# A change to a kernel

A Trainium2 kernel in raw Bass. Each change is traced through the code before it is run; then its result is given, and at the end why.

## The inputs

The reference program's inputs, by name, type and shape:

~~~text
x: float32 [16, 64, 256]
ctx_768: float32 [16, 1024, 192]
L0_xattn_Wq: float32 [256, 256]
L0_xattn_bq: float32 [256]
L0_xattn_Wk: float32 [256, 192]
L0_xattn_bk: float32 [256]
L0_xattn_Wv: float32 [256, 192]
L0_xattn_bv: float32 [256]
L0_attn_w_qkv: float32 [256, 768]
L0_attn_ln_w: float32 [256]
L0_attn_w_proj: float32 [256, 256]
L0_ffn_gate_w: float32 [8, 256]
L0_ffn_w1: float32 [8, 256, 704]
L0_ffn_w2: float32 [8, 704, 256]
L0_ffn_w3: float32 [8, 256, 704]
L0_ffn_sw1: float32 [256, 384]
L0_ffn_sw2: float32 [384, 256]
L0_ffn_sw3: float32 [256, 384]
L1_xattn_Wq: float32 [256, 256]
L1_xattn_bq: float32 [256]
L1_xattn_Wkv: float32 [512, 192]
L1_xattn_bkv: float32 [512]
L1_xattn_Wo: float32 [256, 256]
L1_xattn_bo: float32 [256]
L1_attn_attention_mask: int32 [4, 512]
L1_attn_ln_attn_g: float32 [256]
L1_attn_ln_attn_b: float32 [256]
L1_attn_Wq: float32 [256, 256]
L1_attn_bq: float32 [256]
L1_attn_Wk: float32 [256, 256]
L1_attn_bk: float32 [256]
L1_attn_Wv: float32 [256, 256]
L1_attn_bv: float32 [256]
L1_attn_ln_conv_g: float32 [256]
L1_attn_ln_conv_b: float32 [256]
L1_attn_conv_w: float32 [256, 64, 4]
L1_attn_conv_b: float32 [256]
L1_attn_ln_boom_g: float32 [256]
L1_attn_ln_boom_b: float32 [256]
L1_attn_Wb: float32 [1024, 256]
L1_attn_bb: float32 [1024]
L1_attn_Wu: float32 [256, 1024]
L1_attn_bu: float32 [256]
L1_ffn_router_W: float32 [256, 8]
L1_ffn_router_b: float32 [8]
L1_ffn_W1: float32 [8, 256, 1024]
L1_ffn_b1: float32 [8, 1024]
L1_ffn_W2: float32 [8, 1024, 256]
L1_ffn_b2: float32 [8, 256]
L2_xattn_Wq: float32 [256, 512]
L2_xattn_Wk: float32 [192, 512]
L2_xattn_Wv: float32 [192, 512]
L2_xattn_Wo: float32 [512, 256]
L2_xattn_bo: float32 [256]
L2_attn_theta_log: float32 [128]
L2_attn_nu_log: float32 [128]
L2_attn_gamma_log: float32 [128]
L2_attn_B_re: float32 [128, 256]
L2_attn_B_im: float32 [128, 256]
L2_attn_C_re: float32 [256, 128]
L2_attn_C_im: float32 [256, 128]
L2_attn_D: float32 [256]
L2_ffn_Wg: float32 [256, 8]
L2_ffn_bg: float32 [8]
L2_ffn_W1: float32 [8, 256, 1024]
L2_ffn_W2: float32 [8, 256, 1024]
L2_ffn_W3: float32 [8, 1024, 256]
L3_xattn_Wq: float32 [256, 512]
L3_xattn_Wk: float32 [192, 512]
L3_xattn_Wv: float32 [192, 512]
L3_xattn_Wo: float32 [512, 256]
L3_xattn_bo: float32 [256]
L3_attn_in_proj_w: float32 [256, 1024]
L3_attn_conv_w: float32 [512, 1, 3]
L3_attn_conv_b: float32 [512]
L3_attn_x_proj_w: float32 [512, 544]
L3_attn_dt_proj_w: float32 [512, 512]
L3_attn_dt_proj_b: float32 [512]
L3_attn_out_proj_w: float32 [512, 256]
L3_attn_A_log: float32 [512, 16]
L3_attn_D_param: float32 [512]
L3_ffn_k0: bool [512, 1024]
L3_ffn_k1: bool [1024, 1024]
L3_ffn_k2: bool [1024, 256]
L3_ffn_s0: float32 []
L3_ffn_s1: float32 []
L3_ffn_s2: float32 []
~~~

## The kernel

This version passes the check below. Parts that the changes do not touch are left out, as marked.

~~~python
import concourse.bass as bass
from concourse import mybir
from contextlib import ExitStack
F32 = mybir.dt.float32
F32R = mybir.dt.float32r
U8 = mybir.dt.uint8
I32 = mybir.dt.int32
ALU = mybir.AluOpType
ACT = mybir.ActivationFunctionType
AX = mybir.AxisListType
P = 128
B, S, D = 16, 64, 256
T = B * S
NT = T // P
DC = D // P
SK, CC = 1024, 192
C1 = CC - P
KT = SK // P
HALF = 512
HT = NT // 2
# ... lines 21 to 23 left out
class Chip:
# ... lines 25 to 57 left out
    def load_far(self, sync, loads):
        for to, source in loads:
            sync.dma_start(to, source).then_inc(self.far, 16)
        self.far_loads += len(loads)
    def wait_far(self, eng):
        if self.far_loads:
            eng.wait_ge(self.far, 16 * self.far_loads)
class Stage:
    def __init__(self, chip):
        self.chip, self.nc = chip, chip.nc
# ... lines 68 to 77 left out
    def sbuf(self, *shape, dtype=F32):
        self.chip.names = n = self.chip.names + 1
        return self.stack.enter_context(self.nc.sbuf_tensor(f"buf{n}", list(shape), dtype))
    def psum(self, *shape):
        self.chip.names = n = self.chip.names + 1
        return self.stack.enter_context(self.nc.psum_tensor(f"acc{n}", list(shape), F32))
    def sems(self, n):
        return [self.mine.pop() for _ in range(n)]
# ... lines 86 to 95 left out
    def __init__(self, eng, sem, base=0):
        self.eng, self.sem, self.base, self.n = eng, sem, base, 0
# ... lines 98 to 101 left out
class Statistics:
    def __init__(self, chip, st, src, twice=False, ahead=False):
        self.src, self.twice, self.n, self.ahead = src, twice, chip.norm, ahead
        self.measured, self.rooted = st.sems(2)
        self.raw = st.sbuf(P, NT, 6)
    def tile(self, dve, j):
        n = self.n
        if self.ahead and j == NT - 1:
            return
        dve.bn_stats(self.raw[:, j, :], self.src[:, j, :]).then_inc(self.measured, 1)
        dve.wait_ge(self.measured, 2 * j + 1)
        dve.bn_aggr(n.mv[:, j, :], self.raw[:, j, :]).then_inc(self.measured, 1)
    def close(self, dve):
        if self.ahead:
            return
        n, c = self.n, Chain(dve, self.measured, 2 * NT)
        dve.wait_ge(self.rooted, 1)
        c.link(dve.reciprocal(n.rstd[:, :], n.std[:, :]))
        if self.twice:
            c.link(dve.tensor_tensor(n.var[:, :], n.mv[:, :, 1], n.rstd[:, :], ALU.mult))
            c.link(dve.tensor_tensor(n.var[:, :], n.var[:, :], n.rstd[:, :], ALU.mult))
        c.link(dve.scalar_tensor_tensor(out=n.shift[:, :], in0=n.mv[:, :, 0], scalar=-1.0, in1=n.rstd[:, :],
                                        op0=ALU.mult, op1=ALU.mult))
        if self.twice:
            dve.wait_ge(self.rooted, 2)
            c.link(dve.reciprocal(n.rstd2[:, :], n.std[:, :]))
            c.link(dve.tensor_tensor(n.rstd2[:, :], n.rstd2[:, :], n.rstd[:, :], ALU.mult))
            c.link(dve.scalar_tensor_tensor(out=n.shift2[:, :], in0=n.mv[:, :, 0], scalar=-1.0, in1=n.rstd2[:, :],
                                            op0=ALU.mult, op1=ALU.mult))
    def root(self, act):
        n = self.n
        if self.ahead:
            act.wait_ge(self.measured, 2)
            act.activation(n.std[:, 0:1], n.mv[:, 0, 1:2], ACT.Sqrt, bias=n.eps[:, 0:1])
            return
        act.wait_ge(self.measured, 2 * NT)
        act.activation(n.std[:, :], n.mv[:, :, 1], ACT.Sqrt, bias=n.eps[:, 0:1]).then_inc(self.rooted, 1)
        if self.twice:
            act.wait_ge(self.measured, 2 * NT + 3)
            act.activation(n.std[:, :], n.var[:, :], ACT.Sqrt, bias=n.eps[:, 0:1]).then_inc(self.rooted, 1)
class Ahead:
    def __init__(self, chip, st, statistics, keep, tiles):
        self.chip, self.statistics, self.keep, self.tiles = chip, statistics, keep, tiles
        self.links = 0
        self.rooted, self.inverted, self.normed, self.turned = st.sems(4)
        chip.normed_tiles = tiles
# ... lines 148 to 159 left out
    def root(self, act, j):
        n = self.chip.norm
        act.wait_ge(self.statistics.measured, 2 * j + 2)
        act.activation(n.std[:, j:j + 1], n.mv[:, j, 1:2], ACT.Sqrt, bias=n.eps[:, 0:1]).then_inc(self.rooted, 1)
# ... lines 164 to 179 left out
    def copy(self, act, acc, dst, gain=None):
# ... lines 181 to 186 left out
class FirstHalf:
    def __init__(self, chip, st, statistics, keep, dst, banks):
        self.chip, self.statistics, self.keep, self.dst, self.banks = chip, statistics, keep, dst, banks
        self.scaled, self.by_act, self.by_dve, self.turned = st.sems(4)
        chip.normed_tiles = HT
# ... lines 192 to 211 left out
    def on_scalar(self, act, meanwhile=None):
        n, src = self.chip.norm, self.statistics.src
        def root(x):
            at = slice(2 * x, 2 * x + 2)
            act.wait_ge(self.statistics.measured, 4 * x + 4)
            act.activation(n.std[:, at], n.mv[:, at, 1], ACT.Sqrt, bias=n.eps[:, 0:1]).then_inc(self.statistics.rooted, 1)
# ... lines 218 to 239 left out
        self.chip, self.landed = chip, landed
    def one_tile(self, dve, c, X, j):
        chip, n = self.chip, self.chip.norm
# ... lines 243 to 270 left out
class StepWeights:
    def __init__(self, chip, sb, w):
        C = 4
        self.x_part, self.dt = sb(P, C, HALF), sb(P, C, HALF)
        self.loads = [(self.x_part[:, :, :], w["L3_attn_x_proj_wT"]), (self.dt[:, :, :], w["L3_attn_dt_proj_w"])]
        self.filled, self.copied, self.kept = chip.step_filled, chip.step_copied, chip.step_kept
    def products(self, pe, banks, units):
        C = 4
# ... lines 279 to 291 left out
class FirstKeys:
    UNITS = 6
# ... lines 294 to 338 left out
def idle_products(chip, pe, acc, n):
    for _ in range(n):
        pe.matmul(acc[:, 0:D], chip.ident[:, :], chip.zeros[:, :], start=True, stop=True)
# ... lines 342 to 347 left out
        self.first, self.both, self.dve_copied, self.act_copied = first, both, dve_copied, act_copied
# ... lines 349 to 357 left out
def normed_jobs(chip, src, keep, dst, ident, jobs, loads=(), gain=None, twice=False, sets=(), setup=None, early=None,
# ... lines 359 to 362 left out
    first, chip.normed_tiles = chip.normed_tiles, 0
    late, chip.late = chip.late, None
# ... lines 365 to 367 left out
        by_scalar, by_vector, both, nbanks = LATE_BY_SCALAR, LATE_BY_VECTOR, True, nbanks + DC
    elif first:
        by_scalar, by_vector = (), tuple(range(first, NT))
    with Stage(chip) as st:
# ... lines 372 to 377 left out
        statistics = Statistics(chip, st, stats, ahead=ahead is not None) if stats is not None else None
# ... lines 379 to 395 left out
        work = own(st, turned, banks, features, act_steps, statistics, next_norm) if own is not None else {}
# ... lines 397 to 405 left out
        def source(c, h):
            acc = turned[c][h][:, :]
# ... lines 408 to 547 left out
def matmul_jobs(chip, jobs, loads, setup=None, nbanks=6, then=None, stats=None, twice=False, ahead=(), also=None, first=None,
                between=None):
# ... lines 550 to 559 left out
        statistics = Statistics(chip, st, stats, twice=twice) if stats is not None else None
# ... lines 561 to 631 left out
def copy_out(dst):
    def write(eng, acc):
        return eng.copy(dst, acc) if is_scalar_engine(eng) else eng.tensor_copy(dst, acc)
# ... lines 635 to 637 left out
def halves(h):
    return slice(h * HALF, (h + 1) * HALF)
# ... lines 640 to 644 left out
        self.chip = chip
# ... lines 646 to 654 left out
        chip, par = self.chip, self.par
# ... lines 656 to 700 left out
def lru(chip, X, xn, xnT, ident, w, front, ahead):
# ... lines 702 to 704 left out
    with ExitStack() as es:
# ... lines 706 to 716 left out
        def recurrence(st, turned, banks, features, act_steps, statistics, next_norm):
            driven, steps, turned_back, read_out, added = st.sems(5)
# ... lines 719 to 797 left out
def buffers(chip, es):
    def sb(*shape, dtype=F32):
        chip.names = n = chip.names + 1
        return es.enter_context(chip.nc.sbuf_tensor(f"buf{n}", list(shape), dtype))
    return sb
def tile(j):
    return slice(j * P, (j + 1) * P)
# ... lines 805 to 807 left out
def binary_mlp(chip, X, xn, xnT, ident, w, front, ahead):
# ... lines 809 to 811 left out
    with ExitStack() as es:
# ... lines 813 to 926 left out
        work = {}
# ... lines 928 to 941 left out
def conv_pool_mlp(chip, X, xn, xnT, ident, w, front, ahead):
# ... lines 943 to 946 left out
    with ExitStack() as es:
# ... lines 948 to 953 left out
        with ExitStack() as inner:
# ... lines 955 to 961 left out
            def convolved(st, turned, banks, features, act_steps, statistics, next_norm):
                biased, filled, summed = st.sems(3)
# ... lines 964 to 993 left out
        def pooled(st, turned, banks, features, act_steps, statistics, next_norm):
# ... lines 995 to 998 left out
            projected, evicted, queries_pooled, keyed, keys_pooled, valued, added = st.sems(7)
# ... lines 1000 to 1081 left out
        work = {}
        normed_jobs(chip, H, xn, aT, ident, [], gain=gains[:, 1], stats=H, ahead=xn, own=pooled,
                    then={"act": lambda act, done: work["act"](act)})
        g = sb(P, FC, T)
        jobs = []
        for h in range(2):
            for m in range(FC):
                def write(eng, acc, m=m, h=h):
                    return eng.activation(g[:, m, halves(h)], acc, ACT.Gelu, bias=bb[:, m:m + 1])
# ... lines 1091 to 1094 left out
        normed_jobs(chip, H, xn, aT, ident, jobs, gain=gains[:, 2], rest_at=2, own=add_bias)
        jobs = []
        for j in range(NT):
            def write(eng, acc, j=j):
                if j == 0:
                    eng.wait_ge(chip.last_bias_added, 1)
                eng.tensor_tensor(X[:, j, :], X[:, j, :], H[:, j, :], ALU.add).then_inc(chip.folded, 1)
                eng.wait_ge(chip.folded, j + 1)
                return eng.tensor_tensor(X[:, j, :], X[:, j, :], acc, ALU.add)
            jobs.append(([(g[:, k, tile(j)], Wu[:, k, :]) for k in range(FC)], (P, D), "dve", write))
        matmul_jobs(chip, jobs, [], stats=X, ahead=ahead)
E = 8
def peeled(eng, n, first=1, last=0):
# ... lines 1108 to 1114 left out
def gate_products(chip, X, xn, xnT, ident, gate, gate_bias, logits, loads):
    jobs = []
    for j in range(NT):
        def write(eng, acc, j=j):
            if gate_bias is None:
                return eng.tensor_copy(logits[:, j, :], acc)
            return eng.tensor_tensor(logits[:, j, :], acc, gate_bias, ALU.add)
        jobs.append((j // 4, [(xnT[:, k, tile(j)], gate[:, k, :]) for k in range(DC)], (P, E), "dve", write))
    normed_jobs(chip, X, xn, xnT, ident, jobs, loads=loads, both=True, then={"dve": lambda dve, done: chip.wait_far(dve)})
# ... lines 1124 to 1128 left out
        self.both = self.all_by_expert[:, :, :].rearrange("p e j -> p j e")
# ... lines 1130 to 1197 left out
def routed_experts(chip, X, xn, xnT, ident, logits, K, tables, width, gated, loads_of, ahead, shared=None, step=None, first_kv=None):
# ... lines 1199 to 1205 left out
    with ExitStack() as es:
# ... lines 1207 to 1239 left out
        with Stage(chip) as st:
# ... lines 1241 to 1259 left out
            steps, ranked, numbered, placed, tabled, shifted, exp_done = st.sems(7)
# ... lines 1261 to 1585 left out
SHARED = 384
def shared_and_routed_front(chip, w):
    gate, s1, s3, s2 = front_views(chip, (DC, E), (DC, SHARED), (DC, SHARED), (SHARED // P, D))
    return (gate, s1, s3, s2), [(gate[:, :, :], w["gate_w"]), (s1[:, :, :], w["sw1"]), (s3[:, :, :], w["sw3"]),
                                (s2[:, :, :], w["sw2"])]
def shared_and_routed(chip, X, xn, xnT, ident, w, front, ahead):
    HID = 704
    gate, s1, s3, s2 = front
# ... lines 1594 to 1607 left out
        routed_experts(chip, X, xn, xnT, ident, logits, 2, tables, HID, True, loads_of, ahead, (s1, s3, s2, hid_s), first_kv=chip.first_kv)
def top1_experts_front(chip, w):
    gate, gb = front_views(chip, (DC, E), (E,))
    return (gate, gb), [(gate[:, :, :], w["router_W"]), (gb, w["router_b"].rearrange("o e -> (o e)").partition_broadcast(P))]
def top1_experts(chip, X, xn, xnT, ident, w, front, ahead):
    gate, gb = front
# ... lines 1614 to 1624 left out
        routed_experts(chip, X, xn, xnT, ident, logits, 1, tables, 1024, False, loads_of, ahead, step=chip.step_parts)
def capacity_experts_front(chip, w):
    gate, gb = front_views(chip, (DC, E), (E,))
# ... lines 1628 to 1631 left out
        self.chip, self.w = chip, w
# ... lines 1633 to 1639 left out
def capacity_experts(chip, X, xn, xnT, ident, w, front, ahead):
# ... lines 1641 to 1648 left out
    with ExitStack() as es:
        sb = buffers(chip, es)
        gate, gb = front
# ... lines 1652 to 1913 left out
def one_head_xattn(chip, X, xn, xnT, ident, w, front, ahead):
    nc = chip.nc
    PAIRS, RING = NT, 4
    with ExitStack() as es:
# ... lines 1918 to 1942 left out
        jobs = []
        for h in range(2):
            for n, dst in enumerate((q0, q1)):
                def write(eng, acc, n=n, to=dst[:, halves(h)]):
                    if is_scalar_engine(eng):
                        return eng.activation(to, acc, ACT.Identity, bias=weights.bias[:, n:n + 1])
                    return eng.tensor_scalar(to, acc, weights.bias[:, n:n + 1], None, ALU.add)
# ... lines 1950 to 1960 left out
        with Stage(chip) as st:
# ... lines 1962 to 1970 left out
            acc_y = st.psum(P, HALF)
# ... lines 1972 to 1989 left out
            def _(pe):
# ... lines 1991 to 2037 left out
                for i in range(PAIRS + 3):
                    if i < PAIRS:
                        scores(i)
                    if i == PAIRS + 2:
                        pe.wait_ge(exp_done, PAIRS - 1)
# ... lines 2043 to 2058 left out
            def _(act):
                chip.phases.sines(act)
                def exponent(p):
# ... lines 2062 to 2064 left out
                    act.activation(probs[p % 2][:, :], acc_s[p % 2][:, :], ACT.Exp, bias=shift[:, p:p + 1],
                                   accum_out=total[:, p:p + 1]).then_inc(exp_done, 1)
# ... lines 2067 to 2081 left out
            def _(dve):
                def largest(p):
# ... lines 2084 to 2087 left out
                    dve.scalar_tensor_tensor(out=shift[:, v], in0=negmax[:, v], scalar=of_bias[:, v], in1=of_bias[:, v],
                                             op0=ALU.subtract, op1=ALU.add).then_inc(shift_ready, 1)
# ... lines 2090 to 2102 left out
                def add(p):
                    dve.wait_ge(y_filled, p + 1)
                    dve.tensor_tensor(X[:, p, :], X[:, p, :], acc_y[:, 0:D], ALU.add).then_inc(added, 1)
                    dve.wait_ge(added, p + 1)
                    statistics.tile(dve, p)
                dve.memset(m1[C1:C1 + 1, :], 1.0).then_inc(ones_ready, 1)
                for i in range(PAIRS + 3):
# ... lines 2110 to 2115 left out
                    if 2 <= i <= PAIRS + 1:
                        dve.wait_ge(exp_done, i - 1)
# ... lines 2118 to 2121 left out
        self.chip = chip
# ... lines 2123 to 2155 left out
def load_tokens(chip, X, ident, w, load_first, load_later, weights):
    with Stage(chip) as st:
        spread, filled, phases_in = st.sems(3)
        acc_whole, acc_rest = st.psum(P, DC, 2 * P), st.psum(P, HALF)
        acc_row, acc_bias = acc_rest[:, 0:D], acc_rest[:, D:D + DC + 1]
        zeroed, eps_set, ident_in = st.sems(3)
        x_in = st.sems(4)
        spare = st.psum(P, HALF)
        statistics = Statistics(chip, st, X)
# ... lines 2165 to 2207 left out
def attend_eight(chip, X, xn, xnT, q0, q1, Wv0, Wv1, Wo, bias, first, w, ident, ahead):
# ... lines 2209 to 2213 left out
    with Stage(chip) as st:
# ... lines 2215 to 2225 left out
        acc_y = acc_v[:, 0:2, :].rearrange("p i t -> p (i t)")
        spare = acc_v.rearrange("p i t -> p (i t)")
        keys_in, ctx_in = st.sems(2), st.sems(2)
        (scored, part_most, most_ready, most_turned, top_ready, top_spread, spread_copied, shifted, exp_done, adding,
         partial_ready, summed, inverse_ready, mixed, mixed_copied, values_filled, values_ready, y_filled, added,
         biased, ones_ready) = st.sems(21)
        statistics = Statistics(chip, st, X, ahead=True)
# ... lines 2233 to 2254 left out
        def _(pool):
# ... lines 2256 to 2258 left out
            for p in range(PAIRS):
                t = probsT[p % 2]
                for n in range(2):
                    pool.wait_ge(exp_done, 2 * p + n + 1)
# ... lines 2263 to 2267 left out
                if p >= 2:
                    pool.wait_ge(summed, p - 1)
# ... lines 2270 to 2276 left out
        def _(pe):
# ... lines 2278 to 2307 left out
            def mix_wide(p, following):
# ... lines 2309 to 2315 left out
                for n in range(KT):
                    if n % 4 == 0:
                        pe.wait_ge(exp_done, 2 * p + n // 4 + 1)
# ... lines 2319 to 2331 left out
            def add_up(p):
# ... lines 2333 to 2343 left out
                ins.then_inc(summed, 1)
            def project_values(g):
                pe.wait_ge(mixed_copied, 4 * g + 4)
                if g:
                    pe.wait_ge(added, g)
# ... lines 2349 to 2356 left out
            def project_out(g):
                pe.wait_ge(values_ready, g + 1)
                for i in range(HEADS // 2):
                    ins = pe.matmul(acc_y, values[:, i, :], Wo[:, i, :], start=(i == 0), stop=(i == HEADS // 2 - 1))
                ins.then_inc(y_filled, 1)
# ... lines 2362 to 2387 left out
        def _(act):
# ... lines 2389 to 2393 left out
            def exponent(p, n):
                t = probsT[p % 2][:, 4 * n:4 * n + 4, :]
                act.wait_ge(shifted, 2 * p + n + 1)
                act.activation(t, t, ACT.Exp).then_inc(exp_done, 1)
# ... lines 2398 to 2420 left out
        def _(dve):
# ... lines 2422 to 2439 left out
            def invert(g, x):
                at = slice(x * S, x * S + S)
                dve.wait_ge(summed, 4 * g + 2 * x + 2)
# ... lines 2443 to 2447 left out
            def add(g):
# ... lines 2449 to 2451 left out
                dve.tensor_tensor(X[:, g, :], X[:, g, :], acc_y, ALU.add).then_inc(added, 1)
                dve.wait_ge(added, g + 1)
# ... lines 2454 to 2470 left out
def eight_head_xattn(chip, X, xn, xnT, ident, w, Wq, ahead):
    HEADS, DH = 8, 64
    INNER = HEADS * DH
    MC = INNER // P
    with ExitStack() as es:
        sb = buffers(chip, es)
        q0, q1 = sb(P, B, HEADS, S), sb(P, B, HEADS, S)
        Wv0, Wv1, Wo, bias = sb(P, MC, P), sb(P, MC, P), sb(P, MC, D), sb(P, D)
# ... lines 2479 to 2486 left out
        with ExitStack() as inner:
# ... lines 2488 to 2490 left out
            for h in range(2):
                for m in range(MC):
                    def write(eng, acc, m=m, h=h):
                        dst = qT[:, m, halves(h)]
                        if is_scalar_engine(eng):
                            return eng.activation(dst, acc, ACT.Copy, scale=DH ** -0.5)
                        return eng.tensor_scalar(dst, acc, DH ** -0.5, None, ALU.mult)
# ... lines 2498 to 2500 left out
            for i in range(MC):
                for t, qd in enumerate((q0, q1)):
                    for h in range(2):
                        for e in range(2):
                            at = slice(e * DH, e * DH + DH)
                            def write(eng, acc, qd=qd, n=2 * i + e, h=h):
                                dst = qd[:, 8 * h:8 * h + 8, n, :]
                                src = acc.rearrange("p (b s) -> p b s", s=S)
                                return eng.copy(dst, src) if is_scalar_engine(eng) else eng.tensor_copy(dst, src)
# ... lines 2510 to 2520 left out
def sixteen_head_xattn(chip, X, xn, xnT, ident, w, front, ahead):
    nc = chip.nc
    HEADS, DH = 16, 16
# ... lines 2524 to 2526 left out
    UNITS = 4
    HT = KT // 2
    with ExitStack() as es:
# ... lines 2530 to 2534 left out
        Wo, bias, bv = sb(P, DC, D), sb(P, D), sb(P, DC)
# ... lines 2536 to 2545 left out
        jobs = []
        for h in range(2):
            for m in range(DC):
                def write(eng, acc, m=m, h=h):
                    src = acc.rearrange("p (b s) -> p b s", s=S)
                    for t in range(2):
                        dst = a[:, 8 * h:8 * h + 8, m, t, :]
                        if is_scalar_engine(eng):
                            ins = eng.activation(dst, src, ACT.Identity, bias=shift[:, m, t:t + 1], scale=side[:, t:t + 1])
                        else:
                            ins = eng.tensor_scalar(dst, src, bq[:, m:m + 1], side[:, t:t + 1], ALU.add, ALU.mult)
                    return ins
# ... lines 2558 to 2563 left out
        with Stage(chip) as st:
# ... lines 2565 to 2578 left out
            acc_o, acc_scale, acc_y = acc_oy[:, 0:2 * P], acc_oy[:, 2 * P:4 * P], acc_oy[:, 2 * P:4 * P]
            ctx_in = st.sems(2)
            (scored, max_ready, exp_done, turned, copied_by_dve, copied_by_act, mixed, low_ready, gap_ready, factor_ready,
             part_ready, whole_ready, inverse_ready, weight_ready, spread_ready, spread_turned, scale_ready, scaled_ready,
             both_ready, mixed_ready, y_filled, added, kv_filled, kv_ready, biased) = st.sems(25)
# ... lines 2584 to 2601 left out
            def _(pool):
# ... lines 2603 to 2606 left out
                for q in range(QUADS):
                    x = q % 2
                    pool.wait_ge(low_ready, q + 1)
                    pool.tensor_tensor(gap[:, :, :], per_half(low), negmax[:, x, :, :], ALU.subtract).then_inc(gap_ready, 1)
# ... lines 2611 to 2625 left out
            def _(pe):
                def bank_free(n):
                    if n % 2 == 0:
                        pe.wait_ge(exp_done, UNITS * (after_first(n) // 2) + 1)
# ... lines 2630 to 2650 left out
                def scores(s):
# ... lines 2652 to 2656 left out
                    for i in range(UNITS):
                        if s:
                            pe.wait_ge(exp_done, UNITS * (s - 1) + i + 1)
# ... lines 2660 to 2663 left out
                def turn(s, i):
                    pe.wait_ge(exp_done, UNITS * s + i + 1)
# ... lines 2666 to 2674 left out
                def mix(s):
# ... lines 2676 to 2682 left out
                    if s >= 9 and s % 8 == 1:
                        pe.wait_ge(added, s // 8)
# ... lines 2685 to 2722 left out
            def _(act):
                def project_out(n):
                    b, j = n // 2 // PER_BATCH, n // 2 % PER_BATCH
                    act.wait_ge(kv_filled, after_first(n + 1))
                    if n % 2:
                        if j == 0 and b >= 2:
                            act.wait_ge(scored, UNITS * PER_BATCH * (b - 1))
                        act.activation(kT[b % 2][:, j // 2, halves(j % 2)], bank(n), ACT.Identity,
                                       bias=bk[:, j // 2:j // 2 + 1]).then_inc(kv_ready, 1)
                    else:
                        if j == 0 and b >= 3:
                            act.wait_ge(mixed, PER_BATCH * (b - 2))
                        act.copy(v[b % 3][:, 2 * j:2 * j + 2, :], bank(n).rearrange("p (k d) -> p k d", k=2)
                                 ).then_inc(kv_ready, 1)
                def exponent(s, i):
                    x, h = s // 2 % 2, s % 2
                    act.wait_ge(max_ready, UNITS * s + i + 1)
                    if s >= 2:
                        act.wait_ge(turned, UNITS * (s - 2) + i + 1)
                    act.activation(probs[s % 2][:, i, :], acc_s[i][:, :], ACT.Exp, bias=negmax[:, x, h, i:i + 1],
                                   accum_out=total[:, x, h, i:i + 1]).then_inc(exp_done, 1)
# ... lines 2744 to 2748 left out
                def keep_last(s):
                    act.wait_ge(turned, UNITS * s + 4)
# ... lines 2751 to 2753 left out
                for s in range(STEPS + 1):
                    if s < STEPS:
                        for i in range(UNITS):
# ... lines 2757 to 2759 left out
                    if s < MORE:
                        project_out(kv.UNITS + 2 * s)
                        project_out(kv.UNITS + 2 * s + 1)
                    if s:
                        keep_last(s - 1)
                statistics.root(act)
            @block.vector
            def _(dve):
                def largest(s, i):
                    dve.wait_ge(scored, UNITS * s + i + 1)
                    dve.tensor_reduce(negmax[:, s // 2 % 2, s % 2, i:i + 1], acc_s[i][:, :], AX.X, ALU.max, negate=True
                                      ).then_inc(max_ready, 1)
                def lowest(q):
                    x = q % 2
                    dve.wait_ge(max_ready, 2 * UNITS * (q + 1))
# ... lines 2775 to 2777 left out
                def keep(s, i):
                    dve.wait_ge(turned, UNITS * s + i + 1)
# ... lines 2780 to 2799 left out
                def add(g):
# ... lines 2801 to 2803 left out
                    dve.tensor_tensor(X[:, g, :], X[:, g, :], acc_y, ALU.add).then_inc(added, 1)
                    dve.wait_ge(added, g + 1)
                    statistics.tile(dve, g)
                for s in range(STEPS + 3):
                    if s < STEPS:
                        for i in range(UNITS):
# ... lines 2810 to 2823 left out
                statistics.close(dve)
# ... lines 2825 to 2827 left out
def selective_scan(chip, X, xn, xnT, ident, w, front, ahead):
    nc = chip.nc
    CH, NS = 512, 16
    C = CH // P
    with ExitStack() as es:
        sb = buffers(chip, es)
        u, gate, delta = (sb(P, C, T) for _ in range(3))
        brows = sb(P, NT, NS)
        Win, cw, cb = front
        A, Dp, dtb = sb(P, NS, C), sb(P, C), sb(P, C)
        Wo = sb(P, C, D)
# ... lines 2839 to 2841 left out
        Wx, Wdt = (buffers(chip, early)(P, C, n) for n in (2 * NS, CH))
        rows_dram = nc.dram_tensor("state_rows", [NS, T], F32, kind="Internal").ap()
        with ExitStack() as inner:
            ib = buffers(chip, inner)
            up = ib(P, C, B, S + 2)
            jobs = []
            for m0, h in ((0, 0), (0, 1), (C, 0), (C, 1)):
                for m in range(m0, m0 + C):
                    def write(eng, acc, m=m, h=h):
                        if m < C:
                            return eng.tensor_copy(up[:, m, 8 * h:8 * h + 8, 1:S + 1],
                                                   acc.rearrange("p (b s) -> p b s", s=S))
                        return eng.activation(gate[:, m - C, halves(h)], acc, ACT.Silu)
                    jobs.append((h, [(Win[:, k, tile(m)], xnT[:, k, halves(h)]) for k in range(DC)], (P, HALF),
                                 "dve" if m < C else "act", write))
            def convolve(dve, done):
                c = Chain(dve, done["steps"])
                c.link(dve.engine_nop())
                for m in range(C):
# ... lines 2861 to 2865 left out
            def activate(m):
                def work(act, done):
                    act.wait_ge(done["steps"], 3 * m + 4)
                    act.activation(u[:, m, :], delta[:, m, :], ACT.Silu)
                return work
            def activate_last(act, done):
                activate(C - 1)(act, done)
                chip.wait_far(act)
            normed_jobs(chip, X, xn, xnT, ident, jobs,
                        loads=[(A[:, :, :], w["A_log"]), (Dp[:, :], w["D_param"]), (dtb[:, :], w["dt_proj_b"]),
                               (Wx[:, :, :], w["x_rows_w"]), (Wdt[:, :, :], chip.step_weights), (Wo[:, :, :], w["out_proj_w"])],
# ... lines 2877 to 2879 left out
        with ExitStack() as inner:
            ib = buffers(chip, inner)
            bc = ib(2 * NS, T)
            du = ib(P, C, T)
            e, p = ([ib(P, 2, HALF) for _ in range(2)] for _ in range(2))
            with Stage(chip) as st:
# ... lines 2886 to 2889 left out
                (projected, rows_kept, filled, magnitude, exp_done, links, raised, log_done, du_ready, turned, copied,
                 last_copied, rows_turned, rows_ready, rates_ready, kept) = st.sems(16)
# ... lines 2892 to 2898 left out
                def _(sync):
                    st.clear_other_set(sync)
                    sync.wait_ge(rows_kept, 2)
                    sync.dma_start(rows_dram, bc[NS:2 * NS, :]).then_inc(kept, 16)
                    sync.wait_ge(kept, 16)
                @block.tensor
                def _(pe):
                    def project(h):
                        for k in range(C):
                            ins = pe.matmul(acc_x[h][0:2 * NS, :], Wx[:, k, :], u[:, k, halves(h)],
                                            start=(k == 0), stop=(k == C - 1))
                        ins.then_inc(projected, 1)
                    def step(h):
                        for m in range(C):
                            n = h * C + m
                            if n >= 3:
                                pe.wait_ge(exp_done, n - 2)
                            for k in range(C):
                                ins = pe.matmul(acc_z[n % 3][:, :], Wdt[:, k, tile(m)], u[:, k, halves(h)],
                                                start=(k == 0), stop=(k == C - 1))
# ... lines 2919 to 2940 left out
                    pe.wait_ge(exp_done, 2 * C)
                    idle_products(chip, pe, acc_z[0], 10)
# ... lines 2943 to 2945 left out
                def _(act):
                    def keep_rows(h):
                        act.wait_ge(projected, h + 1)
                        act.copy(bc[:, halves(h)], acc_x[h][0:2 * NS, :]).then_inc(rows_kept, 1)
                    def exponents(h):
                        for m in range(C):
                            n, em = h * C + m, e[m // 2][:, m % 2, :]
# ... lines 2953 to 2958 left out
                            act.activation(em, em, ACT.Exp, scale=-1.0).then_inc(exp_done, 1)
# ... lines 2960 to 2991 left out
                def _(dve):
# ... lines 2993 to 2996 left out
                    def raise_by_one(q):
                        em, pm, z, _, _ = part(q)
                        dve.wait_ge(exp_done, q // 2 * C + q % 2 * 2 + 2)
                        chain.link(dve.tensor_scalar(pm, em, 1.0, None, ALU.add))
                        dve.sem_inc(raised, 1)
                        chain.link(dve.scalar_tensor_tensor(out=em, in0=pm, scalar=-1.0, in1=em, op0=ALU.add,
                                                            op1=ALU.subtract))
                        chain.link(dve.scalar_tensor_tensor(out=z, in0=z, scalar=0.0, in1=em, op0=ALU.max, op1=ALU.subtract))
                    def finish(q):
                        em, pm, z, up, dup = part(q)
                        dve.wait_ge(log_done, q + 1)
                        chain.link(dve.tensor_tensor(z, z, dup, ALU.add))
                        dve.tensor_tensor(dup, z, up, ALU.mult).then_inc(du_ready, 1)
                    for h in range(2):
                        for q in (2 * h, 2 * h + 1):
                            raise_by_one(q)
                        for q in (2 * h, 2 * h + 1):
                            finish(q)
                        if h == 0:
                            for x in range(2):
                                dve.memset(decay[x][:, :, 0:1], 0.0)
                            dve.wait_ge(rows_ready, 1)
                            for j in range(NT):
                                dve.tensor_scalar(diag[0][:, j, :], ident[:, :], brows[:, j, 0:1], None, ALU.mult)
                    dve.wait_ge(turned, 4)
                    dve.tensor_copy(turned_to(3), acc_turn[1][:, :, :, :]).then_inc(last_copied, 1)
        early.close()
        ROUNDS, UNITS = C // 2 * NS, C * NS
        with Stage(chip) as st:
            crow = [st.sbuf(P, T) for _ in range(2)]
            QUADS, STATES = UNITS // 4, 8
# ... lines 3028 to 3035 stand in the diff
            def _(sync):
                st.clear_other_set(sync)
                for m in range(ROUNDS):
                    if m >= 2 and m % 2 == 0:
                        sync.wait_ge(read_by_pool, m)
                    elif m >= 2:
# ... lines 3042 to 3047 stand in the diff
                    m, c = n // 2, chunk(n)
                    if m:
                        pe.wait_ge(diag_ready, m)
                    if n >= 2:
                        pe.wait_ge(scanned, n - 1)
                    for j in range(NT):
                        ins = pe.matmul(acc_d[n % 2][:, tile(j)], xn[:, j, tile(c)] if c < DC else xnT[:, c - DC, tile(j)],
                                        diag[m % 2][:, j, :], start=True, stop=True)
                    ins.then_inc(driven, 1)
                def add_up(n):
                    q, y = n // 4, n % 2
                    if n % (2 * NS) < 2 and n >= 2 * NS:
                        pe.wait_ge(kept, y + 1)
                    for h in range(2):
                        ins = pe.matmul(acc_y[y][:, halves(h)], ident[:, :], state[n % STATES][:, halves(h)],
                                        start=(q % (NS // 2) == 0), stop=(q == NS // 2 - 1 or n >= UNITS - 2))
                    ins.then_inc(summed, 1)
                for n in range(UNITS):
                    drive(n)
                    if n >= 5 and n % 4 in (1, 2):
                        first = n - 5
                        pe.wait_ge(paired, first // 4 * 2 + first % 4 + 1)
                        add_up(first)
                for n in range(UNITS - 4, UNITS):
                    if n < UNITS - 2:
                        pe.wait_ge(read_by_pool, 2 * QUADS - 2 + n % 4 + 1)
# ... lines 3074 to 3079 stand in the diff
                    if m >= 2:
                        act.wait_ge(driven, 2 * m - 2)
                    for j in range(NT):
                        ins = act.activation(diag[m % 2][:, j, :], ident[:, :], ACT.Copy, scale=brows[:, j, m % NS:m % NS + 1])
                    ins.then_inc(diag_ready, 1)
                def decays(n):
                    c, s = chunk(n), n // 2 % NS
                    if n >= 2:
                        act.wait_ge(scanned, n - 1)
                    act.activation(decay[n % 2][:, :, 1:S], delta[:, c, :].rearrange("p (b s) -> p b s", s=S)[:, :, 1:S],
                                   ACT.Exp, scale=A[:, s, c:c + 1]).then_inc(exp_done, 1)
                for m in range(ROUNDS):
                    for y in range(2):
                        if m:
# ... lines 3094 to 3099 stand in the diff
                    if n >= 2:
                        dve.wait_ge(exp_done, n - 1)
                    dve.wait_ge(driven, n + 1)
                    p = n - STATES
                    if p >= 0 and p % 4 < 2:
                        dve.wait_ge(summed, p // 4 * 2 + p % 4 + 1)
                    elif p >= 0:
                        dve.wait_ge(paired, p // 4 * 2 + p % 4 - 1)
                    dve.tensor_tensor_scan(state[n % STATES][:, :], decay[n % 2][:, :, :].rearrange("p b s -> p (b s)"),
                                           acc_d[n % 2][:, :], 0.0, ALU.mult, ALU.add).then_inc(scanned, 1)
                def read_out(n):
                    m = n // 2
                    dve.wait_ge(rows_in[1], m // 2 * 16 + 16)
                    dve.wait_ge(scanned, n + 1)
                    dve.tensor_tensor(state[n % STATES][:, :], state[n % STATES][:, :], crow[1][:, :], ALU.mult
                                      ).then_inc(read_by_dve, 1)
                def keep(c, sums):
                    dve.wait_ge(summed, sums)
                    dve.scalar_tensor_tensor(out=u[:, c, :], in0=u[:, c, :], scalar=Dp[:, c:c + 1], in1=acc_y[c % 2][:, :],
                                             op0=ALU.mult, op1=ALU.add).then_inc(kept, 1)
                for n in range(UNITS):
                    scan(n)
                    if n % 4 >= 2:
                        read_out(n)
                    if n in (2 * NS + 1, 2 * NS + 2):
                        keep(n - 2 * NS - 1, NS + n - 2 * NS - 2)
# ... lines 3126 to 3133 stand in the diff
                    pool.wait_ge(kept, c + 1)
                    pool.tensor_tensor(u[:, c, :], u[:, c, :], gate[:, c, :], ALU.mult).then_inc(gated, 1)
                for q in range(QUADS):
                    for y in range(2):
                        now = state[(4 * q + y) % STATES]
                        pool.wait_ge(rows_in[0], q * 16 + 16)
                        pool.wait_ge(scanned, 4 * q + y + 1)
                        pool.tensor_tensor(now[:, :], now[:, :], crow[0][:, :], ALU.mult).then_inc(read_by_pool, 1)
                    if q < QUADS - 1:
                        for y in range(2):
                            now, other = state[(4 * q + y) % STATES], state[(4 * q + 2 + y) % STATES]
                            pool.wait_ge(read_by_pool, 2 * q + y + 1)
                            pool.wait_ge(read_by_dve, 2 * q + y + 1)
                            pool.tensor_tensor(now[:, :], now[:, :], other[:, :], ALU.add).then_inc(paired, 1)
# ... lines 3148 to 3166 stand in the diff
def local_attention(chip, X, xn, xnT, ident, w, W, ahead):
    nc = chip.nc
    DH = 16
    GROUPS = NT
    with ExitStack() as es:
        sb = buffers(chip, es)
        a, kT, v = sb(P, B, DC, 2, 2, S), sb(P, DC, T), sb(P, B, 8, 2 * DH)
        Wp, side, lnw, mask = sb(P, 4, D), sb(P, DC, 4), sb(P, DC), sb(P, 4)
        twice, causal = sb(P, P, dtype=F32R), sb(P, 8, S, dtype=F32R)
        late = []
        with ExitStack() as inner:
            ib = buffers(chip, inner)
            qk = [ib(P, NT, D) for _ in range(2)]
            twice_in, causal_in = ib(P, P), ib(P, 8, S)
            raw, mv, ms, std = ib(P, 2 * NT, 6), ib(P, 2 * NT, 2), ib(P, 2 * NT), ib(P, 2 * NT)
            jobs = []
            for h in range(2):
                for j in range(4 * h, 4 * h + 4):
                    for n in range(2):
                        jobs.append((h, [(xnT[:, k, tile(j)], W[:, k, n * D:(n + 1) * D]) for k in range(DC)], (P, D),
                                     "act", copy_out(qk[n][:, j, :])))
            for b in range(B):
                for n in range(2):
                    c0 = 2 * D + n * P
                    jobs.append((1, [(xnT[:, k, b * S:(b + 1) * S], W[:, k, c0:c0 + P]) for k in range(DC)],
                                 (slice(n * S, n * S + S), P), ("act", "dve")[b // 4 % 2],
                                 lambda eng, acc, b=b, n=n: copy_out(v[n * S:n * S + S, b, :, 0:DH])(
                                     eng, acc.rearrange("p (h d) -> p h d", d=DH))))
            def statistics_of(n):
                def stats(dve, done):
# ... lines 3197 to 3200 left out
                return stats
# ... lines 3202 to 3221 left out
            def root(act, done):
                act.wait_ge(done["steps"], 4 * NT + 2)
                act.activation(std[:, :], ms[:, :], ACT.Sqrt).then_inc(done["act_steps"], 1)
# ... lines 3225 to 3228 left out
            normed_jobs(chip, X, xn, xnT, ident, jobs,
                        loads=[(Wp[:, :, :], w["w_proj"]), (mask[:, :], w["side"]), (lnw[:, :], w["ln_w"]),
                               (twice_in[:, :], w["twice"]), (causal_in[:, :, :], w["causal"])],
                        sets=[(v[:, :, :, DH:2 * DH], 0.0)], own=one_pass_mask, rest_at=3, at={"dve": {2 * NT + 8: scales}, "act": {2 * NT + 16: root}},
                        then={"act": scale_keys})
            for c in range(DC):
                chip.names += 1
                late.append(es.enter_context(nc.psum_tensor(f"acc{chip.names}", [P, HALF], F32)))
# ... lines 3237 to 3277 left out
        with Stage(chip) as st:
# ... lines 3279 to 3285 left out
            acc_y = st.psum(P, HALF)
            spare = acc_s[0].rearrange("p y i s -> p (y i s)")
            (scored, max_ready, shifted, exp_done, summed, inverted, normed, turned, turned_copied, mixed, mixed_copied,
             y_filled, added, late_kept) = st.sems(14)
            statistics = Statistics(chip, st, X)
# ... lines 3291 to 3294 left out
            def _(sync):
# ... lines 3296 to 3307 left out
                chip.load_far(sync, ahead)
                chip.wait_far(sync)
            @block.tensor
            def _(pe):
# ... lines 3312 to 3357 left out
                def output(g):
                    pe.wait_ge(mixed_copied, g + 1)
                    if g:
                        pe.wait_ge(added, g)
                    for i in range(4):
                        ins = pe.matmul(acc_y[:, 0:D], mT[g % 2][:, i, :], Wp[:, i, :], start=(i == 0), stop=(i == 3))
# ... lines 3364 to 3375 left out
                idle_products(chip, pe, spare, 4)
            @block.scalar
            def _(act):
                def exponent(g):
                    act.wait_ge(shifted, g + 1)
                    act.activation(blocks(probs[g % 3]), blocks(probs[g % 3]), ACT.Exp).then_inc(exp_done, 1)
# ... lines 3382 to 3409 left out
                statistics.root(act)
            @block.vector
            def _(dve):
                def shift(g):
# ... lines 3414 to 3420 left out
                    dve.tensor_tensor(t, s, m[:, :].unsqueeze(2).broadcast_to([P, 16, S]), ALU.subtract
                                      ).then_inc(shifted, 1)
                def normalise(g):
                    t, n = blocks(probs[g % 3]), total[g % 2]
                    dve.wait_ge(exp_done, g + 1)
                    dve.tensor_reduce(n[:, :], t, AX.X, ALU.add).then_inc(summed, 1)
                    dve.wait_ge(summed, g + 1)
# ... lines 3428 to 3430 left out
                def add(g):
                    dve.wait_ge(y_filled, g + 1)
                    dve.tensor_tensor(X[:, g, :], X[:, g, :], acc_y[:, 0:D], ALU.add).then_inc(added, 1)
                    dve.wait_ge(added, g + 1)
# ... lines 3435 to 3442 left out
                statistics.close(dve)
def program(nc, w, out, stages):
    chip = Chip(nc)
    with ExitStack() as es:
        X = es.enter_context(nc.sbuf_tensor("x_tokens", [P, NT, D], F32))
# ... lines 3448 to 3451 left out
        chip.sent_rows = nc.dram_tensor("rows_sent", [TILES * P, D], F32, kind="Internal").ap()
        chip.done_rows = nc.dram_tensor("rows_done", [TILES * P, D], F32, kind="Internal").ap()
        slots = E * int(T / E * 1.25)
        chip.slots_sent = nc.dram_tensor("slots_sent", [slots + E * T, D], F32, kind="Internal").ap()
        chip.slots_done = nc.dram_tensor("slots_done", [slots + 1, D], F32, kind="Internal").ap()
        chip.slots_early = nc.dram_tensor("slots_early", [slots - slots // E + 1, D], F32, kind="Internal").ap()
        chip.sent, chip.done = (r.rearrange("(n p) d -> n p d", p=P) for r in (chip.sent_rows, chip.done_rows))
        chip.norm = Norm(buffers(chip, es))
        chip.late_rows = es.enter_context(nc.sbuf_tensor("late_rows", [P, HT, D], F32))
        chip.row_int = es.enter_context(nc.sbuf_tensor("row_int", [P, 2, NT], I32))
        chip.late_scale = es.enter_context(nc.sbuf_tensor("late_scale", [P, HT], F32))
        chip.phases = Phases(chip, buffers(chip, es), w)
        chip.front = es.enter_context(nc.sbuf_tensor("first_weights", [P, FRONT], F32))
# ... lines 3465 to 3468 left out
        chip.first_loads = fronts[0][1]
        chip.ident = ident
        chip.out = out
        chip.step_weights = nc.dram_tensor("step_weights", [P, 4, HALF], F32, kind="Internal").ap()
        for n, s in enumerate(stages):
# ... lines 3474 to 3484 left out
            if s == "L3_attn":
                chip.signs = es.enter_context(nc.sbuf_tensor("first_signs", [P, DC, 1024], F32R))
# ... lines 3487 to 3634 left out
~~~

## The check

Each version is built for the chip and then run in the instruction-level simulator with its race detector on. The run must end, and the outputs must be finite and agree with the reference within bounds. A version can fail by a data race, a semaphore race, a deadlock, NaN or inf, wrong values, a read of memory that it has not written, or a refusal by the build. The simulator fills memory that was never written with NaN and refuses most reads of bytes that still belong to an earlier tile.

## Change 1, to the kernel above

~~~diff
--- before.py
+++ after.py
@@ -3028,8 +3028,13 @@
             state = [st.sbuf(P, T) for _ in range(STATES)]
             acc_d, acc_y = ([st.psum(P, T) for _ in range(2)] for _ in range(2))
             rows_in = st.sems(2)
-            (diag_ready, exp_done, driven, scanned, read_by_pool, read_by_dve, paired, summed, kept, gated) = st.sems(10)
+            (diag_ready, exp_done, driven, scanned, read_by_pool, read_by_dve, paired, summed, kept, gated, last_gated, projected,
+             added) = st.sems(13)
+            statistics = Statistics(chip, st, X)
             block = st.block()
+            EARLY = 4
+            def out(j):
+                return (acc_d + acc_y)[j // 2][:, j % 2 * HALF:j % 2 * HALF + D]
             def chunk(n):
                 return n // (2 * NS) * 2 + n % 2
             @block.sync
@@ -3042,6 +3047,9 @@
                         sync.wait_ge(read_by_dve, m - 1)
                     sync.dma_start(crow[m % 2][:, :], rows_dram[m % NS:m % NS + 1, :].broadcast_to([P, T])
                                    ).then_inc(rows_in[m % 2], 16)
+                    if m == 2:
+                        chip.load_far(sync, ahead)
+                chip.wait_far(sync)
             @block.tensor
             def _(pe):
                 def drive(n):
@@ -3074,6 +3082,23 @@
                     else:
                         pe.wait_ge(read_by_dve, 2 * QUADS - 2 + n % 4 - 1)
                     add_up(n)
+                def project_out(j, c):
+                    return pe.matmul(out(j), u[:, c, tile(j)], Wo[:, c, :], start=(c == 0), stop=(c == C - 1))
+                for j in range(EARLY):
+                    if j % 2 == 0:
+                        pe.wait_ge(scanned, UNITS - 1 + j // 2)
+                    for c in range(2):
+                        if j == 0:
+                            pe.wait_ge(gated, c + 1)
+                        project_out(j, c)
+                pe.wait_ge(gated, C - 1)
+                pe.wait_ge(last_gated, 1)
+                for j in range(NT):
+                    for c in range(2 if j < EARLY else 0, C):
+                        ins = project_out(j, c)
+                    ins.then_inc(projected, 1)
+                pe.wait_ge(added, 1)
+                idle_products(chip, pe, out(0), 4)
             @block.scalar
             def _(act):
                 def diagonals(m):
@@ -3094,6 +3119,7 @@
                             decays(2 * m + y)
                     if m + 1 < ROUNDS:
                         diagonals(m + 1)
+                statistics.root(act)
             @block.vector
             def _(dve):
                 def scan(n):
@@ -3126,8 +3152,18 @@
                 for c in range(2, C):
                     keep(c, 2 * QUADS + c - 1)
                 dve.wait_ge(kept, C)
-                dve.tensor_tensor(u[:, C - 1, :], u[:, C - 1, :], gate[:, C - 1, :], ALU.mult)
-                dve.wait_ge(gated, C - 1)
+                dve.tensor_tensor(u[:, C - 1, :], u[:, C - 1, :], gate[:, C - 1, :], ALU.mult).then_inc(last_gated, 1)
+                k0 = ahead[0][0].bitcast(U8)
+                chip.wait_far(dve)
+                for j in range(NT):
+                    dve.wait_ge(projected, j + 1)
+                    dve.tensor_tensor(X[:, j, :], X[:, j, :], out(j), ALU.add).then_inc(added, 1)
+                    dve.wait_ge(added, j + 1)
+                    statistics.tile(dve, j)
+                    if 1 <= j <= 4:
+                        k, h = (j - 1) % DC, (j - 1) // DC
+                        dve.tensor_tensor(chip.signs[:, k, halves(h)], k0[:, k, halves(h)], k0[:, DC + k, halves(h)], ALU.subtract)
+                statistics.close(dve)
             @block.gpsimd
             def _(pool):
                 def gates(c):
@@ -3148,19 +3184,6 @@
                     if q in (QUADS // 2 + 1, QUADS // 2 + 2):
                         gates(q - QUADS // 2 - 1)
                 gates(2)
-        jobs = []
-        for j in range(NT):
-            def write(eng, acc, j=j):
-                return eng.tensor_tensor(X[:, j, :], X[:, j, :], acc, ALU.add)
-            jobs.append(([(u[:, k, tile(j)], Wo[:, k, :]) for k in range(C)], (P, D), "dve", write))
-        def first_signs(k, h):
-            def work(dve):
-                k0 = ahead[0][0].bitcast(U8)
-                chip.wait_far(dve)
-                dve.tensor_tensor(chip.signs[:, k, halves(h)], k0[:, k, halves(h)], k0[:, DC + k, halves(h)], ALU.subtract)
-            return work
-        matmul_jobs(chip, jobs, [], stats=X, ahead=ahead,
-                    between={1 + n: first_signs(n % DC, n // DC) for n in range(4)})
 def local_attention_front(chip, w):
     (W,) = front_views(chip, (DC, 3 * D))
     return W, [(W[:, :, :], w["w_qkv"])]
~~~

### Trace

1. The hunks, in order.
 - Semaphores: `st.sems(10)` becomes `st.sems(13)`, adding `last_gated`, `projected`, `added`. `Statistics(chip, st, X)` adds two semaphores and `raw`. `EARLY = 4` and `out(j)` over `acc_d` and `acc_y` are new.
 - Sync: `load_far(sync, ahead)` at m == 2, `wait_far(sync)` after the loop.
 - PE: early and late `project_out` into `out(j)`, then `idle_products` on `out(0)`.
 - Scalar: `statistics.root(act)`.
 - Vector: `last_gated` increment, `gated` wait removed, X adds, statistics, `chip.signs`, `close`.
 - The separate `matmul_jobs` call is removed, with its adds, loads and sign work.

2. Names and counts. Ten old names plus three new ones give 13 for 13. With `rows_in` and the statistics pair the stage takes 17. `sixteen_head_xattn` unpacks 25 in one call, so the set is large enough. `raw` is NT * 6 * 4 = 192 bytes per partition, small growth. No new PSUM is allocated.

3. PSUM geometry. Each `acc_d[i]` and `acc_y[i]` is [128, 1024] fp32, 4096 bytes, two banks; four of them fill eight banks. `out(j)` takes `[j // 2]` and columns `j % 2 * 512` to +256. Thus j=0,1 are the halves of `acc_d[0]`, j=2,3 of `acc_d[1]`, j=4,5 of `acc_y[0]`, j=6,7 of `acc_y[1]`. Every tile has its own bank, and 256 fp32 is 1024 bytes, inside it.

4. Can the open groups disturb each other? Tiles 0 to 3 start at c=0, take c=1, and stay open until c=2,3 later. Tiles 4 to 7 start meanwhile. The Trainium skill's PSUM page says a starting matmul clears the written bits of its own 2 KiB bank on its quadrants only. Eight banks hold eight groups, so the c=2 product of tile 0 still adds.

5. Does the early output overwrite an `acc_d` still being scanned? UNITS = 64. For j=0 the PE does `pe.wait_ge(scanned, UNITS - 1 + j // 2)` = 63, so scans 0 to 62 are done; scan 62 is the last reader of `acc_d[0]`. For j=2 the value is 64, covering scan 63 on `acc_d[1]`. Tiles 1 and 3 follow on the same queue. Closed by that wait.

6. Is `u` final when the PE reads it? Before tile 0, c=0 waits `gated` 1 and c=1 waits `gated` 2. Pool runs gates(0) at q=9, gates(1) at q=10 and gates(2) at the end, each incrementing once. Before c=2,3 the PE waits `gated` 3 and `last_gated` 1, which is attached to the product on `u[:, 3, :]`. That instruction itself follows `dve.wait_ge(kept, C)`. Early products touch only chunks 0 and 1, while `keep` writes chunks 2 and 3.

7. `acc_y` reuse. keep(2) reads `acc_y[0]` and keep(3) `acc_y[1]`. gates(2) waits `kept` 3, so `gated` 3 implies keep(2) completed; `last_gated` follows `kept` 4. The PE writes `out(4)` only after both. The same bank is therefore never read by VectorE while written by TensorE.

8. The sums behind keep. `add_up` runs for 32 read-in pairs (two per quad over 16 quads) and their tail; the tail loop runs n=60..63. The main loop issues n=5,6,9,10,...,61,62, which is firsts 0,1,...,56,57: 30 calls. The tail adds four, 34 in all. keep(3) waits 2*16+3-1 = 34 and keep(2) 33. All are issued before the early projections, so no wait depends on a later PE instruction.

9. Deadlock check. PE waits scanned 64, gated 2, gated 3, last_gated. None of the DVE work leading to `last_gated` waits on `projected`. DVE's `chip.wait_far(dve)` comes after `last_gated` and depends on sync's loads at m=2, which need only `read_by_pool` 2. `added` 1 before the idle products needs `projected` 1, issued earlier. `root` waits `measured` 16, which DVE reaches after tile 7; `close` then waits `rooted` 1. ACT has finished its decays by then. No cycle.

10. The X adds. For j=0: `projected` 1, add, `added` 1, bn_stats, `measured` 1, bn_aggr, `measured` 2. For j=4: `projected` 5, `added` 5, `measured` 9 then 10. For j=7: 8, 8, 15, 16. The add has one PSUM input and one SBUF input, which VectorE may take. Each read of the fresh X goes behind a wait, so the stale same-engine read the vector page warns of does not arise.

11. Does `idle_products` clobber a result? It writes bank 0 through `out(0)[:, 0:D]`. `pe.wait_ge(added, 1)` means VectorE has finished reading `out(0)`. Later DVE reads use banks 1 to 7.

12. The earlier loads. Do they land in memory still in use? `ahead[0][0]` is the next layer's weights. `Win, cw, cb = front` has its `Win` reader in the earlier `normed_jobs`. Besides `k0`, which reads the new weights, the printed reads of this stage include `A`, `Dp`, `Wo`, `u`, `gate`, `delta`, `xn`, `xnT`, `brows` and `ident`, none a view from this layer's `front`. The destination list comes from left-out lines, but `local_attention` likewise loads `ahead` in its last stage. Nothing printed reads this layer's `Win`, `cw` or `cb` here.

13. The `far` total. `activate_last` already waits for the older far loads. The new wait is for 16 times every load, so no partial count from overlapping DMAs can satisfy it early. Sync traces before vector in the printed block order, so `far_loads` includes the new ones when `wait_far(dve)` is built.

14. `chip.signs`. For j=1..4, (k, h) = (0,0), (1,0), (0,1), (1,1), the same four as the old `n % DC, n // DC`. The operands match the removed ones. `k0` is read behind `wait_far`.

15. The removed `dve.wait_ge(gated, C - 1)`: DVE's first `projected` wait sits behind the PE's `gated` 3, so that order persists. The order that the separate `matmul_jobs` stage gave the reads of `u`, by coming after this one, is replaced by the waits in step 6. `Wo` was loaded by `normed_jobs`, in the same list as `A` and `Dp`, two stages before. Operand `n.std` is written by ACT after `measured` 16 and read after `rooted`; no other use is printed in the stage.

16. Weighing. Every bank handover, `u` chunk and count closes on a printed line. The riskiest new access is the early write into `acc_d`, closed by `pe.wait_ge(scanned, UNITS - 1 + j // 2)`; next is the moved `ahead` load, whose target is not printed in full. The forecast is a pass.

Verdict before the run: it passes the check (chance of passing: 86 in 100).

### Result

The version passed the check. It also gave the right result on a Trainium2 chip.

## Why change 1 passed

A near version failed with a data race:

~~~text
PsumBankConflict: PSUM bank conflict (core 0): DVE READ(acc596) and the earlier PE WRITE(acc596) both use PSUM bank 0, partitions 0-31, and nothing orders them: the earlier instruction is PE instruction #9883 and engine DVE is only synchronized with PE instructions through #9882.
Prior Instruction I-23531 :  PE Matmult out=[dt.float32@acc596_set+256:[[1024, 128], [1, 256]]] in=[dt.float32@buf558_set+512:[[1024, 128], [1, 256]], dt.float32@buf551_set+2176:[[4096, 128], [1, 128]]] start_tensor_calc=False stop_tensor_calc=False tile_size=(128, 128) tile_position=(0, 0) 
[cut]
~~~

From that version to this one:

~~~diff
--- before.py
+++ after.py
@@ -3033,6 +3033,7 @@
             statistics = Statistics(chip, st, X)
             block = st.block()
+            EARLY = 4
             def out(j):
-                return acc_d[j // HT][:, j % HT * D:j % HT * D + D]
+                return (acc_d + acc_y)[j // 2][:, j % 2 * HALF:j % 2 * HALF + D]
             def chunk(n):
                 return n // (2 * NS) * 2 + n % 2
@@ -3083,8 +3084,8 @@
                     add_up(n)
                 def project_out(j, c):
-                    return pe.matmul(out(j), u[:, c, tile(j)], Wo[:, c, :], start=(c == 0 and j % 2 == 0), stop=(c == C - 1 and j % 2 == 1))
-                for j in range(NT):
-                    if j % HT == 0:
-                        pe.wait_ge(scanned, UNITS - 1 + j // HT)
+                    return pe.matmul(out(j), u[:, c, tile(j)], Wo[:, c, :], start=(c == 0), stop=(c == C - 1))
+                for j in range(EARLY):
+                    if j % 2 == 0:
+                        pe.wait_ge(scanned, UNITS - 1 + j // 2)
                     for c in range(2):
                         if j == 0:
@@ -3094,8 +3095,9 @@
                 pe.wait_ge(last_gated, 1)
                 for j in range(NT):
-                    for c in range(2, C):
+                    for c in range(2 if j < EARLY else 0, C):
                         ins = project_out(j, c)
                     ins.then_inc(projected, 1)
-                idle_products(chip, pe, acc_y[0], 4)
+                pe.wait_ge(added, 1)
+                idle_products(chip, pe, out(0), 4)
             @block.scalar
             def _(act):
~~~

The change is most easily broken where VectorE starts adding tile j to `X` while TensorE goes on with tile j + 1. `projected` rises once per tile, so `dve.wait_ge(projected, j + 1)` orders the read of `out(j)` only after that tile's last product.

What keeps it right is `(acc_d + acc_y)[j // 2][:, j % 2 * HALF:j % 2 * HALF + D]`: HALF fp32 values fill one 2 KiB bank, so eight tiles use eight banks.

The near version used `j % HT * D`, two tiles to a bank. Its message names a PE write at `acc596_set+256`, operands `+512` and `+2176`: c = 2 and tile 1. VectorE was synchronized only through #9882, likely tile 0's c = 3 product, and likely read `out(0)` in bank 0. Disjoint columns do not help: the Trainium skill's PSUM page makes bank and quadrant the unit of collision.

Spreading into `acc_y` needs two more guards. Tiles 4 to 7 start only after `gated` 3 and `last_gated` 1, so `keep(2)` and `keep(3)` have read `acc_y`. Each group now starts with `start=(c == 0)` in its own bank. The idle products, moved onto bank 0, wait for `added` 1.

The trace in hindsight. Steps 3, 7 and 11 decided it: one bank per tile, `acc_y` released before tile 4, and `added` 1 before the idle products. The trace never stated the main danger, VectorE reading tile j while TensorE writes tile j + 1; step 16 ranked the early write into `acc_d` first instead.

Step 4 is false in "Tiles 4 to 7 start meanwhile": the late loop closes tiles 0 to 3 before tile 4 starts. Step 8 is false in "32 read-in pairs (two per quad over 16 quads)": `if q < QUADS - 1` gives 30 over 15 quads; its total of 34 is right.

Step 12 rested on left-out load targets, and step 15 on the unprinted body of `matmul_jobs`. The pass leaves no reported fault in either in the simulator.

To carry over. When a per-tile semaphore lets VectorE read finished matmul tiles while TensorE continues, map each tile to its 2 KiB PSUM bank and check that the tile being read shares no bank with one still to be written, unless a wait separates them.
